# A change to a kernel

A Trainium2 kernel in raw Bass. Each change is traced through the code before it is run; then its result is given, and at the end why.

## The inputs

From the reference program:

~~~python
kernel_name = 'mk_decoder_preln_d1_seqx_r4_3c2e36'
~~~

The reference program's inputs, by name, type and shape:

~~~text
x: float32 [8, 256, 512]
ctx_2048: float32 [8, 256, 512]
mask_BxSx4224_bf0: bool [8, 256, 1056]
L0_attn_w_qkv: float32 [512, 1536]
L0_attn_w_out: float32 [512, 512]
L0_xattn_wq: float32 [512, 512]
L0_xattn_wk: float32 [512, 512]
L0_xattn_wv: float32 [512, 512]
L0_xattn_wo: float32 [512, 512]
L0_ffn_wg: float32 [512, 8]
L0_ffn_W: float32 [8, 512, 512]
L0_ffn_b: float32 [8, 512]
~~~

## The kernel

This version passes the check below. Parts that the changes do not touch are left out, as marked.

~~~python
import math
from contextlib import ExitStack
import concourse.bass as bass
from concourse import mybir
F32 = mybir.dt.float32
F32R = mybir.dt.float32r
BF16 = mybir.dt.bfloat16
F16 = mybir.dt.float16
I32 = mybir.dt.int32
U32 = mybir.dt.uint32
ALU = mybir.AluOpType
ACT = mybir.ActivationFunctionType
AX = mybir.AxisListType
P = 128
B, S, D = 8, 256, 512
DC = D // P
TB = S // P
NT = B * TB
H, HD = 16, 32
HG = P // HD
G = H // HG
E = 8
STAGED = 3
# ... lines 24 to 27 left out
def free_ap(ap, offset, dims):
    return bass.AP(tensor=ap.tensor, offset=ap.offset + offset, ap=[list(ap.ap[0])] + dims)
def wait(engine, semaphore, value):
    if not isinstance(value, int) or value > 0:
        engine.wait_ge(semaphore, value)
def batch_rows(tensor, b):
    rows = tensor[b * S:(b + 1) * S, :] if isinstance(b, int) else tensor[bass.ds(b * S, S), :]
    return rows.rearrange("(t p) n -> p t n", p=P)
def three_pass(pe_matmul, out, lhs, rhs, first=True, last=True, before_low=None):
    (lh, ll), (rh, rl) = lhs, rhs
    steps = [(a, b) for a, b in zip(lh, rh)] + [(a, b) for a, b in zip(lh, rl)] + [(a, b) for a, b in zip(ll, rh)]
    for i, (a, b) in enumerate(steps):
        if before_low and i == len(lh) + len(rl):
# ... lines 41 to 51 stand in the diff
    scale = float(HD) ** -0.5
    LN_UNIT = 15.0 * math.log(2.0)
    NPROB, NPT = HG, 2 * HG
    with ExitStack() as cx:
        sb = lambda n, s, d=F32: cx.enter_context(nc.sbuf_tensor(n, s, d))
        ps = lambda n, s: cx.enter_context(nc.psum_tensor(n, s, F32))
# ... lines 58 to 68 stand in the diff
        nmax, shift = sb("nmax", [P, H, TB]), sb("shift", [P, H, TB])
        prob = sb("prob", [P, NPROB, 3 * P])
        p_part = sb("p_part", [P, NPROB, 2, 3 * P], F16)
        pt = sb("pt", [P, NPT, 2 * 3, P], F16)
        rsum, rinv = sb("rsum", [P, G, TB, HG]), sb("rinv", [P, G, TB, HG])
        rinv_wide = [sb(f"rinv_wide{i}", [P, TB, HG, HD]) for i in range(2)]
        o_sb = [sb(f"a_o_sb{i}", [P, S]) for i in range(2)]
        ot_hi, ot_lo = experts.place(6, S, D)
        raw = [stage[i][:] for i in (0, 1, 2, 0)]
        ctx_raw = stage[0][:, 2:4, :]
        ctx_t_raw = stage[0][:, 0:2, :].rearrange("p a n -> p (a n)").rearrange("p (c s) -> p c s", c=DC)
        job_ps = [ps(f"a_job{i}", [P, D]) for i in range(3)]
        s_ps = [ps(f"a_s{i}", [P, TB, S]) for i in range(HG)]
# ... lines 82 to 89 left out
        job_done, job_hi, job_ev = sem("a_job_done"), sem("a_job_hi"), sem("a_job_ev")
# ... lines 91 to 96 left out
        on_done, ot_hi_done, ot_done = sem("on_done"), sem("ot_hi_done"), sem("ot_done")
# ... lines 98 to 123 left out
        def next_piece(i):
            hi, lo = views["qkv"[i // DC]]
            cols = slice(i % DC * P, (i % DC + 1) * P)
            return hi[:, :, cols], lo[:, :, cols], stage[i // DC][:, :, cols]
        def wait_next_split(engine, count):
            wait(engine, next_split[0], (count + 1) // 2)
            wait(engine, next_split[1], count // 2)
        def next_low(engine, i):
            hi, lo, src = next_piece(i)
            engine.wait_ge(next_hi, i + 1)
            engine.tensor_tensor(lo, src, hi.bitcast(F32), ALU.subtract).then_inc(next_split[i % 2], 1)
        def first_ctx(i):
            if i == 0:
                hi, lo = views["kt"]
                return hi[:, :, 0:S], lo[:, :, 0:S], ctx_t_raw
            hi, lo = views["values"]
# ... lines 140 to 201 left out
        def parts_of(j, n):
            b, i = bank(j), int(j[1])
            if crossed(j, n):
                kind, i = crossed(j, n)[0], int(crossed(j, n)[1])
                hi, lo = views[{"q": "qt", "k": "kt", "v": "values"}[kind]]
# ... lines 207 to 213 left out
            hi, lo = q_part if j[0] == "q" else k_part
# ... lines 215 to 217 left out
        def _(sp):
            sp.dma_start(xin[:], batch_rows(x, 0)).then_inc(x0_in, 16)
            chunks = lambda w: w.rearrange("(c p) n -> p c n", p=P)
# ... lines 221 to 236 left out
            def slot(n, h):
# ... lines 238 to 279 left out
        def _(pool):
# ... lines 281 to 291 left out
            def v_lower_parts(j, n):
                i, half, before = int(j[1]), v_half(j), v_at(j, n)
# ... lines 294 to 307 left out
            def value_weights(i, piece):
                hi, lo, src = w_piece(piece)
# ... lines 310 to 313 left out
            def slot(n, h):
# ... lines 315 to 365 left out
        def _(act):
# ... lines 367 to 393 left out
            def slot(n, h):
                e = head_at(h, 0, n)
                if e is not None:
                    g, j = divmod(e, HG)
                    act.wait_ge(shift_done, n * H + h + 1)
                    for q, cols in ((0, slice(0, P)), (1, slice(P, 3 * P))):
                        a = nc.scalar.activation(prob[:, e % NPROB, cols], prob[:, e % NPROB, cols], ACT.Exp, scale=-1.0,
                                                 bias=shift[:, e, q:q + 1], accum_out=rsum[:, g, q, j:j + 1])
# ... lines 402 to 438 left out
        def _(pe):
            def job(j, n):
                b, i = bank(j), int(j[1])
                toks = slice(i * P, (i + 1) * P)
                chunks = range(DC)
# ... lines 444 to 471 left out
                elif j[0] in "uw":
                    hi, lo, _ = w_piece(j[0])
# ... lines 474 to 481 left out
                else:
                    hi, lo, _ = w_piece(j)
# ... lines 484 to 487 left out
            def scores(g, n):
# ... lines 489 to 491 left out
                products = ((0, 0), (0, 1), (1, 0))
                for q in range(TB):
                    for a, z in products:
                        for j in range(HG):
                            rows = slice(j * HD, (j + 1) * HD)
# ... lines 497 to 531 left out
            def slot(n, h):
# ... lines 533 to 550 left out
        def _(dve):
# ... lines 552 to 570 left out
            def split_lo(piece):
                dve.wait_ge(w_split_hi, PIECES.index(piece) + 1)
                hi, lo, src = w_piece(piece)
                nc.vector.tensor_tensor(lo, src, hi.bitcast(F32), ALU.subtract).then_inc(w_split, 1)
            def evac(j, n):
                if j in LATE:
                    dve.wait_ge(job_done, job_at(j, n) + 1)
                    dve.wait_ge(xr_in, 16 * n)
                    rows = xr[:, int(j[1]), :]
# ... lines 580 to 584 left out
                hi, lo, src = parts_of(j, n)
# ... lines 586 to 597 left out
            def slot(n, h):
                s = head_at(h, 0, n)
                if s is not None:
                    dve.wait_ge(s_done, n * H + (s // HG + 1) * HG)
                    wait(dve, p_done, n * H + h - NPROB + 1)
# ... lines 603 to 610 left out
                if t is not None:
                    dve.wait_ge(p_hi_done, n * H + h - LO_LAG + 1)
                    nc.vector.tensor_tensor(p_part[:, t % NPROB, 1, :], prob[:, t % NPROB, :], p_part[:, t % NPROB, 0, :],
                                            ALU.subtract).then_inc(p_done, 1)
# ... lines 615 to 632 left out
                if i is not None:
                    hi, lo, src = first_ctx(i)
                    dve.wait_ge(ctx_hi, i + 1)
                    nc.vector.tensor_tensor(lo, src, hi.bitcast(F32), ALU.subtract).then_inc(ctx_split, 1)
# ... lines 637 to 642 left out
            for h in range(H):
                slot(0, h)
            with dve.Fori(1, B - 2) as n:
                for h in range(H):
                    slot(n, h)
            for n in (B - 2, B - 1, B):
                for h in range(H if n < B else H + LO_JOB_LAG):
                    slot(n, h)
class Routing:
    SLOTS_OF = B * S
    ROWS = E * SLOTS_OF + (E + 3) * P
    STEPS = 9
    def __init__(self, nc, cx):
        sb = lambda n, s, d=F32: cx.enter_context(nc.sbuf_tensor("r_" + n, s, d))
        sem = lambda n: cx.enter_context(nc.semaphore("r_" + n))
        self.table = nc.dram_tensor("slots", [self.ROWS, 2], I32).ap()
        self.logits = sb("logits", [P, TB, E])
        self.lmax, self.diff, self.eq = sb("lmax", [P, TB]), sb("diff", [P, TB, E]), sb("eq", [P, TB, E])
        self.ex, self.gsum = sb("ex", [P, TB, E]), sb("gsum", [P, TB])
        self.rank_i, self.rank = sb("rank_i", [P, E], I32), sb("rank", [P, E])
        self.best, self.onehot = sb("best", [P, TB]), sb("onehot", [P, TB, E], BF16)
        self.before, self.ones = sb("before", [P, P], BF16), sb("ones", [P, P], BF16)
        self.next_i, self.next = sb("next_i", [P, E], I32), sb("next", [P, E])
        self.place, self.slot, self.slot_i = sb("place", [P, TB, E]), sb("slot", [P, TB]), sb("slot_i", [P, TB], U32)
        self.entry = sb("entry", [P, TB, 2], I32)
        self.token = sb("token", [P, TB])
        self.ranks_ps = cx.enter_context(nc.psum_tensor("r_ranks", [P, TB + 1, E], F32))
        self.consts, self.token_done, self.entries_in = sem("consts"), sem("token_done"), sem("entries_in")
        self.step, self.diff_done, self.ex_done = sem("step"), sem("diff_done"), sem("ex_done")
        self.onehot_done, self.gate_done = sem("onehot_done"), sem("gate_done")
        self.ranks_done, self.slot_done = sem("ranks_done"), sem("slot_done")
    CONSTS = 8
    def constants(self, nc, pool):
        nc.gpsimd.memset(self.before[:], 1.0).then_inc(self.consts, 1)
        nc.gpsimd.memset(self.ones[:], 1.0).then_inc(self.consts, 1)
        nc.gpsimd.iota(self.rank_i[:], pattern=[[-1, E]], base=E, channel_multiplier=0).then_inc(self.consts, 1)
        nc.gpsimd.iota(self.next_i[:], pattern=[[self.SLOTS_OF, E]], base=0, channel_multiplier=0).then_inc(self.consts, 1)
        nc.gpsimd.iota(self.entry[:, :, 0], pattern=[[P, TB]], base=0, channel_multiplier=1).then_inc(self.token_done, 1)
        pool.wait_ge(self.consts, 4)
        pool.wait_ge(self.token_done, 1)
        nc.gpsimd.tensor_copy(self.rank[:], self.rank_i[:]).then_inc(self.consts, 1)
        nc.gpsimd.tensor_copy(self.next[:], self.next_i[:]).then_inc(self.consts, 1)
# ... lines 685 to 687 left out
    def choose(self, nc, dve, n):
        done = n * self.STEPS
        over_e = lambda t: free_ap(t, 0, [[1, TB], [0, E]])
        nc.vector.tensor_reduce(self.lmax[:], self.logits[:], AX.X, ALU.max).then_inc(self.step, 1)
        dve.wait_ge(self.step, done + 1)
        nc.vector.tensor_tensor(self.diff[:], self.logits[:], over_e(self.lmax[:]), ALU.subtract).then_inc(self.diff_done, 1)
        nc.vector.tensor_tensor(self.eq[:], self.logits[:], over_e(self.lmax[:]), ALU.is_equal).then_inc(self.step, 1)
        dve.wait_ge(self.step, done + 2)
        nc.vector.tensor_tensor(self.eq[:], self.eq[:], free_ap(self.rank[:], 0, [[0, TB], [1, E]]), ALU.mult)\
            .then_inc(self.step, 1)
        dve.wait_ge(self.step, done + 3)
        nc.vector.tensor_reduce(self.best[:], self.eq[:], AX.X, ALU.max).then_inc(self.step, 1)
        dve.wait_ge(self.step, done + 4)
        nc.vector.tensor_tensor(self.onehot[:], self.eq[:], over_e(self.best[:]), ALU.is_equal).then_inc(self.onehot_done, 1)
    def gates(self, nc, dve, n):
        done = n * self.STEPS
        dve.wait_ge(self.ex_done, n + 1)
        nc.vector.tensor_reduce(self.gsum[:], self.ex[:], AX.X, ALU.add).then_inc(self.step, 1)
        dve.wait_ge(self.step, done + 5)
        dve.wait_ge(self.token_done, n + 1)
        nc.vector.reciprocal(self.entry[:, :, 1].bitcast(F32), self.gsum[:]).then_inc(self.gate_done, 1)
    def exponentials(self, nc, act, n):
        act.wait_ge(self.diff_done, n + 1)
        nc.scalar.activation(self.ex[:], self.diff[:], ACT.Exp).then_inc(self.ex_done, 1)
    def count(self, nc, pe, n):
        pe.wait_ge(self.onehot_done, n + 1)
        out, oh = self.ranks_ps, self.onehot
        nc.tensor.matmul(out[:, 0, :], self.before[:], oh[:, 0, :], start=True, stop=True)
        for t in range(TB):
            nc.tensor.matmul(out[:, t + 1, :], self.ones[:], oh[:, 0, :], start=True, stop=False)
            m = nc.tensor.matmul(out[:, t + 1, :], (self.before if t + 1 < TB else self.ones)[:], oh[:, 1, :],
                                 start=False, stop=True)
        m.then_inc(self.ranks_done, 1)
    assert TB == 2
    def place_tokens(self, nc, dve, n):
        done = n * self.STEPS
        dve.wait_ge(self.ranks_done, n + 1)
        nc.vector.tensor_tensor(self.place[:], self.ranks_ps[:, 0:TB, :], free_ap(self.next[:], 0, [[0, TB], [1, E]]),
                                ALU.add).then_inc(self.step, 1)
        dve.wait_ge(self.step, done + 6)
        nc.vector.tensor_tensor(self.place[:], self.place[:], self.onehot[:], ALU.mult).then_inc(self.step, 1)
        nc.vector.tensor_tensor(self.next[:], self.next[:], self.ranks_ps[:, TB, :], ALU.add).then_inc(self.step, 1)
        dve.wait_ge(self.step, done + 8)
        nc.vector.tensor_reduce(self.slot[:], self.place[:], AX.X, ALU.add).then_inc(self.step, 1)
        dve.wait_ge(self.step, done + 9)
        nc.vector.tensor_copy(self.slot_i[:], self.slot[:]).then_inc(self.slot_done, 1)
    def store_entries(self, nc, pool, tick, n):
        pool.wait_ge(self.gate_done, n + 1)
        pool.wait_ge(self.slot_done, n + 1)
        pool.sem_inc(tick, 1)
        for t in range(TB):
            pool.indirect_dma_start(self.table, bass.IndirectOffsetOnAxis(ap=self.slot_i[:, t:t + 1], axis=0),
                                    self.entry[:, t, :], None).then_inc(self.entries_in, 16)
    def next_tokens(self, nc, pool, tick, n):
        pool.wait_ge(self.entries_in, (n + 1) * 16 * TB)
        pool.sem_inc(tick, 1)
        nc.gpsimd.tensor_scalar(self.token[:], self.token[:], float(S), None, ALU.add).then_inc(self.consts, 1)
        pool.wait_ge(self.consts, n + self.CONSTS + 1)
        pool.sem_inc(tick, 1)
        nc.gpsimd.tensor_copy(self.entry[:, :, 0], self.token[:]).then_inc(self.token_done, 1)
class Blocks:
    COUNT = NT + E - 1
    AHEAD, LOOK = 4, 3
    RX = 6
# ... lines 752 to 754 left out
    def __init__(self, nc, cx, x2n, stage):
        sb = lambda n, s, d=F32: cx.enter_context(nc.sbuf_tensor("k_" + n, s, d))
        sem = lambda n: cx.enter_context(nc.semaphore("k_" + n))
        self.x2n, self.stage = x2n, stage
        columns = self.COUNT + self.LOOK
        self.upto = sb("upto", [P, E, E])
        self.full_i, self.full = sb("full_i", [P, NT], I32), sb("full", [P, NT])
        self.block_i, self.block_no = sb("block_i", [P, columns], I32), sb("block_no", [P, columns])
        self.first_i, self.first = sb("first_i", [P, E], I32), sb("first", [P, E])
        self.number, self.over = sb("number", [P, E]), sb("over", [P, E, NT])
        self.blocks, self.cum, self.end = sb("blocks", [P, E]), sb("cum", [P, E, E]), sb("end", [P, E])
        self.reach, self.known = sb("reach", [P, 1 + E]), sb("known", [P, E])
        self.skip, self.more, self.base = sb("skip", [P, E - 1]), sb("more", [P, E - 1]), sb("base", [P, self.REST])
        self.past, self.at = sb("past", [P, self.REST, E]), sb("at", [P, self.REST, E - 1])
        self.at_sum, self.owner = sb("at_sum", [P, self.REST]), sb("owner", [P, self.REST])
        self.at_i, self.owner_i = sb("at_i", [P, columns], I32), sb("owner_i", [P, columns], I32)
        self.tab, self.gather_no = sb("tab", [P, columns, 2], I32), sb("gather_no", [P, self.RX, 1], U32)
        self.consts, self.step = sem("consts"), sem("step")
        self.known_done, self.at_done, self.owner_done = sem("known_done"), sem("at_done"), sem("owner_done")
        self.tab_in, self.rows_in = ([sem(f"{n}{i}") for i in range(self.RX)] for n in ("tab_in", "rows_in"))
        self.first_no_done = sem("first_no_done")
        self.steps = 0
# ... lines 777 to 790 left out
    def then(self, dve, instruction):
        self.steps += 1
        instruction.then_inc(self.step, 1)
        dve.wait_ge(self.step, self.steps)
# ... lines 795 to 845 left out
    def entries(self, sp, table, i, k):
# ... lines 847 to 851 left out
        place = self.tab[:, m, :] if isinstance(m, int) else self.tab[:, bass.ds(m, 1), :].rearrange("p o c -> p (o c)")
        sp.dma_start(place, table[bass.ds(row, P), :]).then_inc(self.tab_in[k % self.RX], 16)
    def rows(self, k, columns):
        place, part = divmod(k % self.RX, self.RX // STAGED)
        first_column = part * 2 * D
        return self.stage[place][:].rearrange("p c n -> p (c n)")[:, first_column + columns.start:
                                                                  first_column + columns.stop]
    def gather(self, pool, tick, k, batches):
        pool.sem_inc(tick, 1)
        pool.indirect_dma_start(self.rows(k, slice(0, 2 * D)), None, self.x2n[0:batches * S, :],
                                bass.IndirectOffsetOnAxis(ap=self.gather_no[:, k % self.RX, :], axis=0),
                                bounds_check=batches * S - 1, oob_is_err=False).then_inc(self.rows_in[k % self.RX], 16)
    def first_gather(self, nc, pool, tick, experts, k):
        if k % (self.RX // STAGED) == 0:
            experts.wait_split(pool, experts.last_in(k // (self.RX // STAGED)))
        pool.wait_ge(self.tab_in[k], 16)
        nc.gpsimd.tensor_copy(self.gather_no[:, k, :], self.tab[:, k, 0:1]).then_inc(self.first_no_done, 1)
# ... lines 869 to 910 stand in the diff
    RING = 7
    KEYS = 2 * S
    KC = KEYS // P
    with ExitStack() as cx:
        sb = lambda n, s, d=F32: cx.enter_context(nc.sbuf_tensor("b_" + n, s, d))
        sem = lambda n: cx.enter_context(nc.semaphore("b_" + n))
        wo_raw = bias_sb[:, 0:DC * D].rearrange("p (c n) -> p c n", c=DC)
        views = cross_views(experts)
        wt_hi, wt_lo = ({n: views[n][part] for n in CROSS_PLACES} for part in range(2))
        (kt_hi, kt_lo), (xt_hi, xt_lo), (qt_hi, qt_lo) = views["kt"], views["xt"], views["qt"]
        (v_hi, v_lo), (pt_hi, pt_lo), (ot_hi, ot_lo) = views["values"], views["pt"], views["ot"]
        wg_sb = sb("wg", [P, DC, E])
        flat = stage[CONTEXTS][:].rearrange("p c n -> p (c n)")
        cin = flat[:, 0:TB * D].rearrange("p (t n) -> p t n", t=TB)
        cin_t = flat[:, TB * D:].rearrange("p (c n) -> p c n", c=DC)
# ... lines 926 to 930 left out
        prob = sb("prob", [P, TB, KEYS])
# ... lines 932 to 936 left out
        ring = [cx.enter_context(nc.psum_tensor(f"b_bank{i}", [P, D], F32)) for i in range(RING)]
# ... lines 938 to 944 left out
        job_done, job_hi, job_ev = sem("job_done"), sem("job_hi"), sem("job_ev")
# ... lines 946 to 951 left out
        LAST = "s0 s1 p0 p1 o0 o1 o2 o3 y0 y1 Y0 l0 Y1 l1".split()
# ... lines 953 to 956 left out
        def count(j, n, kind):
            return n * len(kind(ORDER)) + kind(order(n)).index(j)
        done_at = lambda j, n: count(j, n, list) + 1
        ev_at = lambda j, n: count(j, n, ev_jobs) + 1
# ... lines 961 to 965 left out
        def bank(j, n):
            return ring[order(n).index(j) % RING]
        def parts_of(j, n):
            b, i = bank(j, n), int(j[-1])
            toks = slice(i * P, (i + 1) * P)
            chunked = b[:, :].rearrange("p (c n) -> p c n", c=DC)
# ... lines 972 to 975 left out
            return {"X": lambda: (xt_hi[:, :, toks], xt_lo[:, :, toks], chunked),
# ... lines 977 to 979 left out
                    "p": lambda: (pt_hi[:, 2 * i:2 * i + 2, :], pt_lo[:, 2 * i:2 * i + 2, :],
                                  b[:, :].rearrange("p (c n) -> p c n", c=2)),
# ... lines 982 to 993 stand in the diff
            load_ctx_t(1)
            sp.dma_start(wo_raw, chunks(wo)).then_inc(wo_in, 16)
            sp.dma_start(cin, batch_rows(ctx, 1)).then_inc(c_in, 16)
            sp.wait_ge(x1_out, 16 * (B - 1))
            sp.dma_start(xin[:], batch_rows(x1, 2)).then_inc(x_in, 16)
# ... lines 999 to 1008 stand in the diff
                        sp.wait_ge(xn_ready, n * TB)
                        sp.dma_start(xin[:], batch_rows(x1, n + 2)).then_inc(x_in, 16)
# ... lines 1011 to 1014 left out
                sp.wait_ge(job_ev, ev_at("y1", n))
                sp.dma_start(batch_rows(x2n[:, 0:D], n), x2_sb[:]).then_inc(x2_out, 16)
                if more:
                    sp.dma_start(xr[:], batch_rows(x1, n + 1)).then_inc(xr_in, 16)
# ... lines 1019 to 1021 left out
            with sp.Fori(1, B - 2) as n:
# ... lines 1023 to 1040 stand in the diff
        def _(pool):
            nc.gpsimd.memset(expo[:], -0.5).then_inc(consts, 1)
# ... lines 1043 to 1056 left out
            nc.gpsimd.tensor_tensor(wt_lo["o"], wo_raw, wt_hi["o"].bitcast(F32), ALU.subtract).then_inc(wo_split, 1)
# ... lines 1058 to 1066 left out
                routing.next_tokens(nc, pool, tick_pool, n - 1)
            experts.low(nc.gpsimd, 0)
# ... lines 1069 to 1079 stand in the diff
            def rstd_tile(t):
                pool.wait_ge(ln3_dve, (B - 1) * 5 + 3 * (t + 1))
                nc.gpsimd.tensor_tensor(rstd[:, 1, t:t + 1], veps[:, 1, t:t + 1], expo[:, t:t + 1], ALU.pow)\
                    .then_inc(ln3_rstd, 1)
            blocks.first_gather(nc, pool, tick_pool, experts, 0)
            rstd_tile(0)
# ... lines 1086 to 1092 stand in the diff
                act.wait_ge(job_done, done_at(j, n))
                hi, _, src = parts_of(j, n)
                nc.scalar.copy(hi, src).then_inc(job_hi, 1)
            def ctx_hi(k):
                act.wait_ge(c_in, 16 * k)
                nc.scalar.copy(v_hi[:, 0:TB, :], cin).then_inc(c_hi, 1)
            def ctx_t_hi(k):
                act.wait_ge(ct_in, 16 * k)
                nc.scalar.copy(kt_hi[:, :, 0:S], cin_t).then_inc(ct_hi, 1)
            def batch(n):
                for j in order(n):
                    if j[0] == "s":
                        q = int(j[1])
                        act.wait_ge(mx_done, n * TB + q + 1)
                        nc.scalar.activation(prob[:, q, :], bank(j, n)[:, :], ACT.Exp, scale=scale,
                                             bias=nmax[:, q:q + 1], accum_out=rsum[:, q:q + 1]).then_inc(ex_done, 1)
# ... lines 1109 to 1112 left out
                    for e in FREE.get((j, n), ()) if isinstance(n, int) else ():
                        experts.high(nc, act, e)
                    if j == route_after(n) and order(n) is ORDER and has_routing(n):
                        routing.exponentials(nc, act, n - 1)
                    if j == "o3" and order(n) is ORDER:
# ... lines 1118 to 1121 left out
                batch(n)
            batch(B - 2)
# ... lines 1124 to 1130 stand in the diff
            def wait_bank(j, n):
                before = order(n).index(j) - RING
# ... lines 1133 to 1142 left out
                else:
                    pe.wait_ge(job_ev, ev_at(last, of))
            def job(j, n):
# ... lines 1146 to 1148 left out
                rows = slice(i * P, (i + 1) * P)
                chunks = range(DC)
                if j[0] in "XY":
                    if j == "X0":
                        wait(pe, xn_ready, n * TB)
# ... lines 1154 to 1158 left out
                elif j[0] in "qk":
                    if j == "q0":
                        pe.wait_ge(job_ev, ev_at("X1", n))
# ... lines 1162 to 1168 left out
                elif j[0] == "s":
                    if i == 0 and not (isinstance(n, int) and n == 0):
                        pe.wait_ge(job_ev, ev_at("k3", n - 1))
# ... lines 1172 to 1183 left out
                elif j[0] == "o":
                    if i == 0:
                        pe.wait_ge(job_ev, ev_at("p1", n))
                        wait(pe, c_split, n)
# ... lines 1188 to 1191 left out
                elif j[0] == "y":
# ... lines 1193 to 1196 left out
                    hi, lo = (last_ot_hi, last_ot_lo) if order(n) is LAST else (ot_hi, ot_lo)
# ... lines 1198 to 1222 left out
        def _(dve):
# ... lines 1224 to 1243 left out
            def lo_part(j, n):
                dve.wait_ge(job_hi, hi_at(j, n))
                hi, lo, src = parts_of(j, n)
                nc.vector.tensor_tensor(lo, src, hi.bitcast(F32), ALU.subtract).then_inc(job_ev, 1)
# ... lines 1248 to 1262 left out
            def add_output(j, n):
                i = int(j[1])
                if i == 0:
                    dve.wait_ge(xr_in, 16 * (n + 1))
                    wait(dve, x2_out, 16 * n)
                    dve.wait_ge(rinv_done, n + 1)
                dve.wait_ge(job_done, done_at(j, n))
                nc.vector.scalar_tensor_tensor(x2_sb[:, i, :], bank(j, n)[:, :], rinv[:, i:i + 1], xr[:, i, :],
                                               ALU.mult, ALU.add).then_inc(job_ev, 1)
            def move_rows(j, n):
                dve.wait_ge(job_done, done_at(j, n))
                nc.vector.tensor_copy(xt3[:, :, int(j[1]) * P:(int(j[1]) + 1) * P],
                                      bank(j, n)[:, :].rearrange("p (c n) -> p c n", c=DC)).then_inc(job_ev, 1)
            def move_logits(j, n):
                dve.wait_ge(job_done, done_at(j, n))
                nc.vector.tensor_copy(routing.logits[:, int(j[1]), :], bank(j, n)[:, 0:E]).then_inc(job_ev, 1)
            def batch(n):
                of = {"s": scores_max, "y": add_output, "Y": move_rows, "l": move_logits}
                for j in order(n):
                    of.get(j[0], lo_part)(j, n)
                    if j == route_after(n) and has_routing(n):
                        dve.wait_ge(job_ev, ev_at("l1", n - 1))
# ... lines 1285 to 1295 left out
                    if j == "y1":
                        dve.wait_ge(job_ev, ev_at("y1", n))
                        dve.sem_inc(tick, 1)
                        norm_stats(1, n, x2_sb, ln3_dve)
                    if j == "k1":
                        wait(dve, xn3_out, 16 * n)
# ... lines 1302 to 1305 left out
            def tile_stats(t, n):
                first = n * 5 + 3 * t
                dve.wait_ge(job_ev, ev_at(f"y{t}", n))
# ... lines 1309 to 1314 left out
                nc.vector.tensor_scalar(veps[:, 1, t:t + 1], mv[:, 1, t, 1:2], EPS, None, ALU.add).then_inc(ln3_dve, 1)
            def tile_apply(t, n):
                if t == 0:
                    wait(dve, xn3_out, 16 * n)
                dve.wait_ge(ln3_rstd, n + 1 + t)
                nc.vector.tensor_scalar(xn3_sb[:, t, :], x2_sb[:, t, :], mv[:, 1, t, 0:1], rstd[:, 1, t:t + 1],
                                        ALU.subtract, ALU.mult).then_inc(xn3_ready, 1)
            def last_batch(n):
                dve.wait_ge(job_ev, ev_at("l1", n - 1))
                dve.sem_inc(tick, 1)
# ... lines 1325 to 1357 stand in the diff
            dve.wait_ge(routing.consts, Routing.CONSTS)
            with dve.Fori(1, B - 2) as n:
# ... lines 1360 to 1362 left out
            products.dve(dve)
class Products:
    N = B * S
    BLOCKS, AHEAD, LOOK, RX, KNOWN = Blocks.COUNT, Blocks.AHEAD, Blocks.LOOK, Blocks.RX, Blocks.KNOWN
# ... lines 1367 to 1373 left out
    def __init__(self, nc, cx, ident, routing, blocks, experts, x2n_out, bias_sb, bias_in, out):
        sb = lambda n, s, d=F32: cx.enter_context(nc.sbuf_tensor("c_" + n, s, d))
        sem = lambda n: cx.enter_context(nc.semaphore("c_" + n))
        self.nc, self.ident, self.routing, self.blocks, self.experts = nc, ident, routing, blocks, experts
        self.x2n_out, self.bias_sb, self.bias_in, self.out = x2n_out, bias_sb, bias_in, out
        self.xt_hi, self.xt_lo = sb("xt_hi", [P, 2, D], F32R), sb("xt_lo", [P, 2, D], F32R)
        self.scatter_no = sb("scatter_no", [P, self.RX, 1], U32)
        self.out_done = [sem(f"out_done{i}") for i in range(self.RX)]
        self.tick_pool, self.tick_act = sem("tick_pool"), sem("tick_act")
        self.gather_no_done, self.scatter_no_done = sem("gather_no_done"), sem("scatter_no_done")
        self.t_done, self.xt_hi_done, self.xt_done = sem("t_done"), sem("xt_hi_done"), sem("xt_done")
        self.y_done, self.bias_done, self.fin_done = sem("y_done"), sem("bias_done"), sem("fin_done")
    def take(self, banks, y_sb):
        self.t_ps, self.y_ps, self.y_sb = banks[0:2], banks[2:4], y_sb
# ... lines 1388 to 1395 left out
    def sync(self, sp):
        routing, blocks = self.routing, self.blocks
        BLOCKS, LOOK, RX, KNOWN = self.BLOCKS, self.LOOK, self.RX, self.KNOWN
# ... lines 1399 to 1406 left out
    def pool(self, pool):
        nc, routing, blocks, experts = self.nc, self.routing, self.blocks, self.experts
        BLOCKS, AHEAD, RX, KNOWN, BEHIND, YB, N = self.BLOCKS, self.AHEAD, self.RX, self.KNOWN, self.BEHIND, self.YB, self.N
# ... lines 1410 to 1416 left out
        def gather(i, k):
            m = number_of(i, k)
            if isinstance(i, int) and k % (RX // STAGED) == 0:
                experts.wait_split(pool, experts.last_in(k // (RX // STAGED)))
# ... lines 1421 to 1434 left out
        def step(i, k):
# ... lines 1436 to 1444 left out
    def act(self, act):
        nc, routing, blocks = self.nc, self.routing, self.blocks
        BLOCKS, AHEAD, LOOK, RX = self.BLOCKS, self.AHEAD, self.LOOK, self.RX
# ... lines 1448 to 1452 left out
        def gather_numbers(i, k):
            act.wait_ge(tab_in[k % RX], (turn(i, k) + 1) * 16)
            act.sem_inc(tick_act, 1)
            nc.scalar.copy(gather_no[:, k % RX, :], column(tab, i, k, 0)).then_inc(gather_no_done, 1)
        def scatter_numbers(i, k):
            nc.scalar.copy(scatter_no[:, k % RX, :], column(tab, i, k, 0)).then_inc(scatter_no_done, 1)
        def step(i, k):
            m = number_of(i, k)
            act.wait_ge(t_done, m + 1)
            nc.scalar.copy(xt_hi[:, k % 2, :], t_ps[k % 2][:, :]).then_inc(xt_hi_done, 1)
# ... lines 1463 to 1468 left out
    def pe(self, pe):
        nc, ident, routing, blocks, experts = self.nc, self.ident, self.routing, self.blocks, self.experts
        BLOCKS, RX, KNOWN = self.BLOCKS, self.RX, self.KNOWN
        number_of, turn, rows, rows_in, owner_i = blocks.number_of, blocks.turn, blocks.rows, blocks.rows_in, blocks.owner_i
# ... lines 1473 to 1475 left out
        def transposes(i, k):
# ... lines 1477 to 1480 left out
            for c in range(DC):
                t = nc.tensor.transpose(t_ps[k % 2][:, c * P:(c + 1) * P],
                                        rows(k, slice(D + c * P, D + (c + 1) * P)), ident[:])
            t.then_inc(t_done, 1)
        def product(i, k):
            m = number_of(i, k)
            if k == KNOWN:
                pe.wait_ge(blocks.owner_done, 1)
# ... lines 1489 to 1494 stand in the diff
                           ([xt_hi[:, k % 2, c * P:(c + 1) * P] for c in range(DC)],
                            [xt_lo[:, k % 2, c * P:(c + 1) * P] for c in range(DC)]),
                           ([wt_hi[:, c, bass.ds(e * D, D)] for c in range(DC)],
                            [wt_lo[:, c, bass.ds(e * D, D)] for c in range(DC)]))
            y.then_inc(y_done, 1)
        def step(i, k):
# ... lines 1501 to 1508 stand in the diff
        product(0, BLOCKS - 1)
    def dve(self, dve):
        nc, routing, blocks, experts = self.nc, self.routing, self.blocks, self.experts
        BLOCKS, RX, KNOWN, YB = self.BLOCKS, self.RX, self.KNOWN, self.YB
        number_of, turn, rows, owner_i = blocks.number_of, blocks.turn, blocks.rows, blocks.owner_i
        column, tab, bias_sb, bias_in, out_done = self.column, blocks.tab, self.bias_sb, self.bias_in, self.out_done
# ... lines 1515 to 1520 stand in the diff
                dve.wait_ge(blocks.owner_done, 1)
            e = dve.value_load(owner_i[0:1, bass.ds(m, 1)] if not isinstance(m, int) else owner_i[0:1, m:m + 1],
                               min_val=0, max_val=E - 1)
# ... lines 1524 to 1530 stand in the diff
            dve.wait_ge(bias_done, m + 1)
            gate = column(tab, i, k, 1).bitcast(F32)
            nc.vector.scalar_tensor_tensor(y_sb[k % YB], y_sb[k % YB], gate, rows(k, slice(0, D)),
                                           ALU.mult, ALU.add).then_inc(fin_done, 1)
        def step(i, k):
            m = number_of(i, k)
# ... lines 1537 to 1542 stand in the diff
                finish(i, k - 1)
        self.blocks_loop(dve, step)
        finish(0, BLOCKS - 1)
def program(nc, x, ctx, ctx_t, w_qkv, w_out, wq, wk, wv, wo, wg, w, bias, out):
    with ExitStack() as cx:
        ident = cx.enter_context(nc.sbuf_tensor("ident", [P, P], F32))
        x1 = nc.dram_tensor("x1", [B * S, D], F32).ap()
        x2n = nc.dram_tensor("x2n", [B * S, 2 * D], F32).ap()
        stage_tensor = lambda i: cx.enter_context(nc.sbuf_tensor(f"stage{i}", [P, DC, D], F32))
        stage = [stage_tensor(i) for i in range(STAGED)]
        sem = lambda n: cx.enter_context(nc.semaphore(n))
        x1_out, x1_last_out, x2n_out = sem("x1_out"), sem("x1_last_out"), (sem("x2_out"), sem("xn3_out"))
# ... lines 1555 to 1561 stand in the diff
        blocks = Blocks(nc, cx, x2n, stage)
        bias_sb, bias_in = cx.enter_context(nc.sbuf_tensor("bias_sb", [P, E * D], F32)), sem("bias_in")
        experts.add_stages(bias_sb)
        x2_sb, xn3_sb = rows_tensor("x2_sb"), rows_tensor("xn3_sb")
        products = Products(nc, cx, ident, routing, blocks, experts, x2n_out, bias_sb, bias_in, out)
        cross_attention(nc, ident, routing, blocks, products, x1, x1_out, x1_last_out, ctx, ctx_t, wo, wg,
                        x2n, x2n_out, xin, xr, xn, x2_sb, xn3_sb, bias, bias_sb, bias_in, stage, w, experts)
def kernel(x, ctx_2048, mask_BxSx4224_bf0, L0_attn_w_qkv, L0_attn_w_out, L0_xattn_wq, L0_xattn_wk, L0_xattn_wv,
# ... lines 1570 to 1573 left out
    rows = lambda t: np.ascontiguousarray(np.asarray(t).reshape(B * S, D))
# ... lines 1575 to 1587 left out
~~~

## The check

Each version is built for the chip and then run in the instruction-level simulator with its race detector on. The run must end, and the outputs must be finite and agree with the reference within bounds. A version can fail by a data race, a semaphore race, a deadlock, NaN or inf, wrong values, a read of memory that it has not written, or a refusal by the build. The simulator fills memory that was never written with NaN and refuses most reads of bytes that still belong to an earlier tile. The race detector takes semaphore waits and drains, with what follows from them, as order. Queue order serves between TensorE's matmuls and transposes, except in the row-tile case below; on another engine it does not order a compute instruction's write after an earlier compute instruction's read, whatever the distance. It also counts as data races, when nothing orders them, two engines on one PSUM bank and 32-partition quadrant, reads included; two matmuls from different row tiles of one tiling mode into one bank and quadrant; and two Pool instructions in which different Q7 cores both read or both write the same 16 partitions, the cores being counted from each operand's start partition. A wait on an engine's compute instruction covers its earlier compute instructions. Most reads of SBUF or PSUM bytes last written under another tensor's name are refused, padding included.

## Change 1, to the kernel above

~~~diff
--- before.py
+++ after.py
@@ -41,11 +41,11 @@
             before_low()
         ins = pe_matmul(out, a, b, start=first and i == 0, stop=last and i == len(steps) - 1)
     return ins
-CROSS_PLACES = {"q": 0, "k": 1, "v": 2, "o": 6}
+CROSS_PLACES = {"q": 0, "k": 1, "v": 2, "o": 7}
 def cross_views(experts):
     views = {n: experts.place(e) for n, e in CROSS_PLACES.items()}
     views.update(kt=experts.place(3), xt=experts.place(4, 0, S), qt=experts.place(4, S, D), values=experts.place(5),
-                 pt=experts.place(7, 0, S), ot=experts.place(7, S, D))
+                 pt=experts.place(6, 0, S), ot=experts.place(6, S, D))
     return views
 def self_attention(nc, ident, x, w_qkv, w_out, x1, xin, xr, xn, x1_out, x1_last_out, stage, stage_in, next_weights,
                    ctx, ctx_t, experts):
@@ -58,11 +58,11 @@
         sem = lambda n: cx.enter_context(nc.semaphore(n))
         views = cross_views(experts)
         w_hi, w_lo = zip(*(experts.place(e) for e in (3, 2, 5)))
-        wo_hi, wo_lo = experts.place(7)
+        wo_hi, wo_lo = experts.place(6)
         stats, mv = sb("a_stats", [P, TB, 6]), sb("a_mv", [P, TB, 2])
         veps, rstd, expo = sb("a_veps", [P, TB]), sb("a_rstd", [P, TB]), sb("a_expo", [P, TB])
         xt_hi, xt_lo = views["xt"]
-        q_part, k_part = experts.place(4, S, D), experts.place(6, 0, S)
+        q_part, k_part = experts.place(4, S, D), experts.place(7, 0, S)
         v_part = [sb(f"v_part{i}", [P, TB, D], BF16) for i in range(3)]
         v_rest = sb("v_rest", [P, 2 * TB, D // 2])
         mask = sb("mask", [P, 2 * P])
@@ -869,42 +869,49 @@
         pool.wait_ge(self.first_no_done, k + 1)
         self.gather(pool, tick, k, B - 1)
 class ExpertWeights:
-    BUFFER = (0, 1, 4, 3, 2, 0, 2, 1)
-    HIGH_ORDER = (0, 1, 2, 4, 3, 5, 7, 6)
-    def __init__(self, nc, cx, stage):
+    BUFFER = (0, 1, 0, 1, 2, 3, 4, 2)
+    def __init__(self, nc, cx, stage, xin, xn):
         sb = lambda n: cx.enter_context(nc.sbuf_tensor(n, [P, DC, E * D], F32R))
         sem = lambda n: cx.enter_context(nc.semaphore("e_" + n))
-        self.hi, self.lo, self.stage = sb("w_hi"), sb("w_lo"), [t[:] for t in stage]
-        self.hi_done = sem("hi_done")
+        self.hi, self.lo = sb("w_hi"), sb("w_lo")
+        self.stage, self.rows = [[t[:]] for t in stage], [xin[:], xn[:]]
+        self.hi_done, self.split = sem("hi_done"), sem("split")
         self.loaded = [sem(f"in{i}") for i in range(max(self.BUFFER) + 1)]
-        self.split = [sem(f"split{i}") for i in range(max(self.BUFFER) + 1)]
     def add_stages(self, bias_sb):
-        self.stage += [bias_sb[:, i * DC * D:(i + 1) * DC * D].rearrange("p (c n) -> p c n", c=DC) for i in range(2)]
+        self.stage += [[bias_sb[:, 0:DC * D].rearrange("p (c n) -> p c n", c=DC)], self.rows]
     def place(self, e, start=0, stop=D):
         return [t[:, :, e * D + start:e * D + stop] for t in (self.hi, self.lo)]
     def earlier(self, e):
-        return self.BUFFER[:e].count(self.BUFFER[e])
+        return [i for i in range(e) if self.BUFFER[i] == self.BUFFER[e]]
+    def parts(self, e):
+        parts = self.stage[self.BUFFER[e]]
+        size = DC // len(parts)
+        return [(part, slice(i * size, (i + 1) * size)) for i, part in enumerate(parts)]
     def load(self, sp, w, e):
-        b = self.BUFFER[e]
-        wait(sp, self.split[b], self.earlier(e) * DC)
-        sp.dma_start(self.stage[b], w[e].rearrange("(c p) n -> p c n", p=P)).then_inc(self.loaded[b], 16)
+        if self.earlier(e):
+            self.wait_split(sp, self.earlier(e)[-1])
+        for part, chunks in self.parts(e):
+            sp.dma_start(part, w[e][chunks.start * P:chunks.stop * P, :].rearrange("(c p) n -> p c n", p=P))\
+                .then_inc(self.loaded[self.BUFFER[e]], 16)
     def high(self, nc, act, e):
-        act.wait_ge(self.loaded[self.BUFFER[e]], 16 * (self.earlier(e) + 1))
-        nc.scalar.copy(self.place(e)[0], self.stage[self.BUFFER[e]]).then_inc(self.hi_done, 1)
+        loads = sum(len(self.parts(i)) for i in self.earlier(e) + [e])
+        act.wait_ge(self.loaded[self.BUFFER[e]], 16 * loads)
+        for part, chunks in self.parts(e):
+            m = nc.scalar.copy(self.place(e)[0][:, chunks, :], part)
+        m.then_inc(self.hi_done, 1)
     def low(self, engine, e, pieces=range(DC)):
         hi, lo = self.place(e)
-        b = self.BUFFER[e]
-        engine.wait_ge(self.hi_done, self.HIGH_ORDER.index(e) + 1)
+        engine.wait_ge(self.hi_done, e + 1)
+        if e and pieces[0] == 0:
+            self.wait_split(engine, e - 1)
         for c in pieces:
-            engine.tensor_tensor(lo[:, c, :], self.stage[b][:, c, :], hi[:, c, :].bitcast(F32), ALU.subtract)\
-                .then_inc(self.split[b], 1)
+            part, chunks = next(p for p in self.parts(e) if c in range(p[1].start, p[1].stop))
+            engine.tensor_tensor(lo[:, c, :], part[:, c - chunks.start, :], hi[:, c, :].bitcast(F32), ALU.subtract)\
+                .then_inc(self.split, 1)
     def wait_split(self, engine, e):
-        engine.wait_ge(self.split[self.BUFFER[e]], DC * (self.earlier(e) + 1))
+        engine.wait_ge(self.split, e * DC + DC)
     def last_in(self, b):
         return max(e for e in range(E) if self.BUFFER[e] == b)
-    def all_split(self, engine):
-        for b in range(len(self.split)):
-            self.wait_split(engine, self.last_in(b))
 def cross_attention(nc, ident, routing, blocks, products, x1, x1_out, x1_last_out, ctx, ctx_t, wo, wg,
                     x2n, x2n_out, xin, xr, xn, x2_sb, xn3_sb, bias, bias_sb, bias_in, stage, w, experts):
     scale = float(D) ** -0.5
@@ -982,12 +989,17 @@
                     "o": lambda: (ot_hi[:, i, :], ot_lo[:, i, :], b[:, 0:S])}[j[0]]()
         last_ot_hi, last_ot_lo = ((t[:].rearrange("p k n -> p (k n)")).rearrange("p (c n) -> p c n", c=DC)
                                   for t in (products.xt_hi, products.xt_lo))
-        products.take(ring, (xin[:, 0, :], xin[:, 1, :], xn[:, 0, :]))
+        products.take(ring, (xr[:, 0, :], xr[:, 1, :], prob[:, 0, :]))
         block = cx.enter_context(nc.Block())
         @block.sync
         def _(sp):
             chunks = lambda t: t.rearrange("(c p) n -> p c n", p=P)
             channels = lambda b: ctx_t[b * D:(b + 1) * D, :] if isinstance(b, int) else ctx_t[bass.ds(b * D, D), :]
+            half = E * D // 2
+            def load_bias(i):
+                sp.dma_start(bias_sb[:, i * half:(i + 1) * half],
+                             bass.AP(tensor=bias.tensor, offset=bias.offset + i * half, ap=[[0, P], [1, half]]))\
+                    .then_inc(bias_in, 16)
             load_ctx_t = lambda b: sp.dma_start(cin_t, chunks(channels(b))).then_inc(ct_in, 16)
             sp.wait_ge(unused_done, 2)
             sp.dma_start(routing.table.rearrange("(p k) c -> p k c", p=P), unused).then_inc(init_in, 16)
@@ -999,10 +1011,11 @@
             sp.wait_ge(x1_last_out, 16)
             sp.dma_start(xr[:], batch_rows(x1, 0)).then_inc(xr_in, 16)
             sp.dma_start(wg_sb[:], chunks(wg)).then_inc(wg_in, 16)
-            for e in (0, 1, 2):
+            for e in (0, 1):
                 experts.load(sp, w, e)
             sp.wait_ge(wo_split, 2)
-            experts.load(sp, w, 3)
+            experts.load(sp, w, 5)
+            load_bias(1)
             def batch(n, more, load):
                 if load:
                     if not (isinstance(n, int) and n == 0):
@@ -1023,18 +1036,19 @@
                 batch(n, True, True)
             sp.wait_ge(ct_split, B - 1)
             sp.wait_ge(c_split, B - 1)
-            experts.load(sp, w, 4)
+            for e in (4, 2):
+                experts.load(sp, w, e)
+            sp.wait_ge(job_ev, ev_at("X1", B - 2))
+            experts.load(sp, w, 6)
             batch(B - 2, True, False)
-            for e in (5, 7, 6):
+            for e in (3, 7):
                 experts.load(sp, w, e)
             sp.wait_ge(blocks.known_done, 2)
             sp.wait_ge(routing.entries_in, 16 * TB * (B - 1))
             for k in range(Blocks.KNOWN):
                 blocks.entries(sp, routing.table, 0, k)
-            for e in (2, 3):
-                experts.wait_split(sp, e)
-            sp.dma_start(bias_sb[:], bass.AP(tensor=bias.tensor, offset=bias.offset, ap=[[0, P], [1, E * D]]))\
-                .then_inc(bias_in, 16)
+            experts.wait_split(sp, 5)
+            load_bias(0)
             batch(B - 1, False, False)
             products.sync(sp)
         @block.gpsimd
@@ -1069,11 +1083,9 @@
             rstd_ln3(B - 2)
             routing.store_entries(nc, pool, tick_pool, B - 3)
             experts.low(nc.gpsimd, 1)
+            experts.low(nc.gpsimd, 2)
             routing.next_tokens(nc, pool, tick_pool, B - 3)
-            experts.low(nc.gpsimd, 2)
             routing.store_entries(nc, pool, tick_pool, B - 2)
-            for e in (4, 3):
-                experts.low(nc.gpsimd, e)
             routing.next_tokens(nc, pool, tick_pool, B - 2)
             for stored in x2n_out:
                 pool.wait_ge(stored, 16 * (B - 1))
@@ -1086,7 +1098,7 @@
             blocks.first_gather(nc, pool, tick_pool, experts, 1)
             rstd_tile(1)
             products.pool(pool)
-        FREE = {("q3", B - 2): (0,), ("k3", B - 2): (1,), ("v1", B - 2): (2,), ("p1", B - 1): (4, 3), ("o3", B - 1): (5, 7)}
+        FREE = {("q3", B - 2): (0,), ("k3", B - 2): (1,), ("v1", B - 2): (2,), ("p1", B - 1): (3, 4), ("o3", B - 1): (5, 6)}
         @block.scalar
         def _(act):
             def hi_part(j, n):
@@ -1124,7 +1136,7 @@
             routing.exponentials(nc, act, B - 2)
             batch(B - 1)
             act.wait_ge(job_done, done_at("y1", B - 1))
-            experts.high(nc, act, 6)
+            experts.high(nc, act, 7)
             products.act(act)
         @block.tensor
         def _(pe):
@@ -1325,33 +1337,37 @@
                 routing.choose(nc, dve, n - 1)
                 scores_max("s0", n)
                 scores_max("s1", n)
-                routing.gates(nc, dve, n - 1)
                 lo_part("p0", n)
                 lo_part("p1", n)
                 routing.place_tokens(nc, dve, n - 1)
+                routing.gates(nc, dve, n - 1)
                 nc.vector.reciprocal(rinv[:], rsum[:]).then_inc(rinv_done, 1)
+                lo_part("o0", n)
+                experts.low(nc.vector, 3, (0, 1))
+                lo_part("o1", n)
+                experts.low(nc.vector, 3, (2, 3))
+                lo_part("o2", n)
+                experts.low(nc.vector, 4, (0, 1))
+                lo_part("o3", n)
                 blocks.known_blocks(nc, dve, routing)
-                for j in ("o0", "o1", "o2", "o3"):
-                    lo_part(j, n)
-                experts.low(nc.vector, 5)
                 add_output("y0", n)
                 tile_stats(0, n)
-                experts.low(nc.vector, 7, (0, 1))
-                tile_apply(0, n)
+                experts.low(nc.vector, 4, (2, 3))
                 add_output("y1", n)
                 tile_stats(1, n)
+                tile_apply(0, n)
+                experts.low(nc.vector, 5, (0,))
+                tile_apply(1, n)
                 move_rows("Y0", n)
-                tile_apply(1, n)
-                experts.low(nc.vector, 7, (2,))
+                experts.low(nc.vector, 5, (1,))
                 move_logits("l0", n)
                 move_rows("Y1", n)
-                experts.low(nc.vector, 7, (3,))
-                experts.low(nc.vector, 6, (0,))
+                experts.low(nc.vector, 5, (2, 3))
                 move_logits("l1", n)
                 dve.wait_ge(job_ev, ev_at("l1", n))
                 dve.sem_inc(tick, 1)
                 routing.choose(nc, dve, n)
-                experts.low(nc.vector, 6, (1, 2, 3))
+                experts.low(nc.vector, 6, (0, 1))
                 routing.gates(nc, dve, n)
                 routing.place_tokens(nc, dve, n)
             batch(0)
@@ -1489,6 +1505,7 @@
             e = pe.value_load(owner_i[0:1, bass.ds(m, 1)] if not isinstance(m, int) else owner_i[0:1, m:m + 1],
                               min_val=0, max_val=E - 1)
             pe.wait_ge(xt_done, m + 1)
+            pe.wait_ge(experts.split, e * DC + DC)
             if k >= 2:
                 pe.wait_ge(bias_done, m - 1)
             y = three_pass(nc.tensor.matmul, y_ps[k % 2][:, :],
@@ -1501,8 +1518,6 @@
             transposes(i, k)
             if isinstance(i, int) and k == 0:
                 routing.count(nc, pe, B - 1)
-            if isinstance(i, int) and k == 1:
-                experts.all_split(pe)
             if k >= 1:
                 product(i, k - 1)
         self.blocks_loop(pe, step)
@@ -1515,6 +1530,7 @@
         t_ps, y_ps, y_sb, xt_hi, xt_lo = self.t_ps, self.y_ps, self.y_sb, self.xt_hi, self.xt_lo
         xt_hi_done, xt_done, y_done, bias_done, fin_done = (self.xt_hi_done, self.xt_done, self.y_done, self.bias_done,
                                                             self.fin_done)
+        LOWS = {0: (6, (2, 3)), 2: (7, (0, 1)), 3: (7, (2, 3))}
         def finish(i, k):
             m = number_of(i, k)
             if k == KNOWN:
@@ -1524,7 +1540,7 @@
             if k >= YB:
                 dve.wait_ge(out_done[(k - YB) % RX], (turn(i, k - YB) + 1) * 16)
             if isinstance(i, int) and k == 0:
-                dve.wait_ge(bias_in, 16)
+                dve.wait_ge(bias_in, 32)
             dve.wait_ge(y_done, m + 1)
             nc.vector.tensor_tensor(y_sb[k % YB], y_ps[k % 2][:, :], bias_sb[:, bass.ds(e * D, D)], ALU.add)\
                 .then_inc(bias_done, 1)
@@ -1537,6 +1553,8 @@
             dve.wait_ge(xt_hi_done, m + 1)
             nc.vector.tensor_tensor(xt_lo[:, k % 2, :], t_ps[k % 2][:, :], xt_hi[:, k % 2, :].bitcast(F32),
                                     ALU.subtract).then_inc(xt_done, 1)
+            if isinstance(i, int) and k in LOWS:
+                experts.low(nc.vector, *LOWS[k])
             if isinstance(i, int) and k == 1:
                 blocks.other_blocks(nc, dve, routing)
             if k >= 1:
@@ -1555,7 +1573,7 @@
         rows_tensor = lambda n: cx.enter_context(nc.sbuf_tensor(n, [P, TB, D], F32))
         xin, xr, xn = rows_tensor("xin"), rows_tensor("xr"), rows_tensor("xn")
         stage_in = [sem(f"stage_in{i}") for i in range(STAGED)]
-        experts = ExpertWeights(nc, cx, stage)
+        experts = ExpertWeights(nc, cx, stage, xin, xn)
         self_attention(nc, ident, x, w_qkv, w_out, x1, xin, xr, xn, x1_out, x1_last_out, stage, stage_in, (wq, wk, wv),
                        ctx, ctx_t, experts)
         routing = Routing(nc, cx)
~~~

### Trace

1. Hunks in order.
- CROSS_PLACES and cross_views: cross "o" moves from place 6 to 7; cross pt and ot move from place 7 to 6.
- self_attention: wo_hi/wo_lo go from place 7 to 6; k_part goes from place(6, 0, S) to place(7, 0, S).
- ExpertWeights: new BUFFER, one `split` semaphore, buffer 4 made of xin and xn, experts in numeric order.
- cross_attention take(): y_sb becomes xr[0], xr[1], prob[0].
- sync: bias in two halves, loads 0, 1, 5, 4, 2, 6, 3, 7.
- gpsimd: lows 0, 1, 2 only. scalar: FREE gives (3, 4) and (5, 6); high 7 last.
- vector: lows 3 to 6 spread over the last batch, gates after place_tokens.
- Products: PE waits `split` per block; LOWS on DVE; bias_in 32; all_split removed.
- program: xin and xn passed in.

2. Places in w_hi/w_lo of self-attention's own operands, listed after the change: w_hi from 3, 2, 5; wo on 6, columns 0:512 of every chunk; q_part on 4, S:D; k_part on 7, 0:S; xt on 4, 0:S. One more name takes a place there: `ot_hi, ot_lo = experts.place(6, S, D)`. It stands outside all hunks. Question: does it meet wo? `place` returns `t[:, :, e * D + start:e * D + stop]`, so ot is columns 6*512+256 to 6*512+512 = 3328:3584 of each of the 4 chunks. wo, `wo_hi, wo_lo = experts.place(6)`, is columns 3072:3584 of the same tensors. They overlap in columns 256:512 of wo, hi and lo both. Before the change wo was at 3584:4096, and 6 held k_part (0:S) and ot (S:D), disjoint. So a conflict is introduced here.

3. Is it live? The self-attention output projection multiplies ot by the whole wo for every batch; `job_ps` banks are [P, D], 512 outputs wide. ot is produced anew for each of the 8 batches (`ot_hi_done`, `ot_done`), while the weights are split once (`wo_split`). If wo is split first, ot of batch 0 replaces the upper half of wo, and the x1 columns 256:512 become products with attention outputs in place of weights. If ot comes first, the wo split destroys ot of batch 0, and the next batch's ot destroys wo. Either order gives wrong x1 for nearly all tokens. Values stay finite, since both operands are ordinary numbers, and LayerNorm follows.

4. Would a race be reported before that? Later batches: a write of ot for n+1 must already follow the matmuls that read ot of n, and those are the ones that read wo, so the wo reads are ordered too. The first ot write against the wo split is a write pair; the engines and waits of the split's high part and of the ot split are in left-out lines. Pool writes the low part (`out_weights`), ahead of much later work in its queue, and a wait on a later compute instruction of an engine covers that one. A race there is possible, not shown.

5. Cross side of the swap. Cross wo at 7 meets only self-attention's k_part, written in the earlier phase. Cross pt/ot on 6 are written in the cross phase. high(6) runs at ("o3", B-1): pt is last read by the o jobs, ot by y of B-2, because LAST takes `last_ot_hi`. high(7) waits `done_at("y1", B - 1)`, after the last read of wo. That side is consistent.

6. Semaphore `split`. Pool: low 0 to 4, low 1 to 8, low 2 to 12. DVE low 3 waits 12, reaches 16; low 4 waits 16, reaches 20; low 5 reaches 24; 6 (0, 1) reaches 26, then LOWS[0] gives 28; LOWS[2], LOWS[3] give 30 and 32. `wait_split(engine, e - 1)` chains the engines, so each threshold has one producer set. High order is 0, 1, 2, 3, 4, 5, 6, 7, matching `e + 1`.

7. Loads and cycles on SP. load(2) waits split 4, that is low 0, needing high 0 after q3 of B-2. That batch's x rows were prefetched by batch B-3, so SP's batch(B-2) is not needed first. load(6) writes xin and xn after X1 of B-2 is evacuated; LAST has no X job, and no further x row is loaded, so both are free. load(7) waits split 20: DVE low 4 (2, 3) follows y0, which needs xr and x2_out from SP's batch(B-2), already issued. tile_apply(0), which needs the Pool's rstd_tile(0) after tab_in[0], comes after low 4. wait_split(5) follows the entries loads, so the Pool can proceed. No cycle shows.

8. Loaded counts: buffers 0, 1, 2 wait 16 then 32; buffer 4 gets two DMAs and waits 32, the complete sum. The DMA page of the Trainium skill says only the full increment means all data landed, which this respects. Bias halves are 2048 columns each; half 1 does not touch wo_raw (0:2048), half 0 waits split 24, expert 5's last read. `bias_in` 32 covers both.

9. Products. Gather k = 4 waits last_in(2) = 7, split 32, which DVE step 3 gives. Steps 0 to 3 need blocks 0 to 3 only, gathered ahead (AHEAD = 4), and finish(0) to finish(2) need no out_done with three y_sb buffers. PE's `e * DC + DC` for early blocks is reached by then in ordinary routing. The new y_sb rows, xr and prob, have their last use in batch B-1, before fin work.

10. Weighing: the certain fault is the overlap of self-attention's ot with wo in place 6, columns S:D. It spoils x1 on every schedule. The unordered first write pair is only possible and would be reported as a race. The rest of the change closes on the printed lines. The forecast is finite but wrong output values, with a data race as the second choice.

Verdict before the run: it gives wrong values (chance of passing: 4 in 100).

### Result

The version failed with a data race.

~~~text
RaceCondition: Single-core race (core 0)
WRITE(w_lo) without proper synchronization with prior op READ(w_lo) which is PE instruction #698, but this WRITE is only synchronized with PE instructions through #640.
Prior Instruction I-2726 :  PE Matmult out=[dt.float32@a_job1_set:[[512, 128], [1, 512]]] in=[dt.float32r@w_lo_set+15360:[[16384, 128], [1, 512]], dt.float32r@w_hi_set+15616:[[16384, 128], [1, 128]]] start_tensor_calc=False stop_tensor_calc=False tile_size=(128, 128) tile_position=(0, 0) 
Current Instruction I-801 :  PL TensorTensor out=[dt.float32r@w_lo_set+15616:[[16384, 128], [1, 256]]] in=[dt.float32@a_o_sb1_set:[[256, 128], [1, 256]], dt.float32@w_hi_set+15616:[[16384, 128], [1, 256]]] op=AluOpType.subtract  update:S[ot_done]++1
~~~

## Trying a fix

Step 2 found it: `w_lo` +15616 is place 6, chunk 1, column 256, so Pool I-801 writes `ot_lo` into wo, read by PE I-2726. Self-attention's ot must move to free place 7. Separately, `place_tokens` before `gates` reaches only `done + 5`, then waits for `done + 6`.

~~~diff
--- before.py
+++ after.py
@@ -74,5 +74,5 @@
         rinv_wide = [sb(f"rinv_wide{i}", [P, TB, HG, HD]) for i in range(2)]
         o_sb = [sb(f"a_o_sb{i}", [P, S]) for i in range(2)]
-        ot_hi, ot_lo = experts.place(6, S, D)
+        ot_hi, ot_lo = experts.place(7, S, D)
         raw = [stage[i][:] for i in (0, 1, 2, 0)]
         ctx_raw = stage[0][:, 2:4, :]
@@ -1340,6 +1340,6 @@
                 lo_part("p0", n)
                 lo_part("p1", n)
+                routing.gates(nc, dve, n - 1)
                 routing.place_tokens(nc, dve, n - 1)
-                routing.gates(nc, dve, n - 1)
                 nc.vector.reciprocal(rinv[:], rsum[:]).then_inc(rinv_done, 1)
                 lo_part("o0", n)
~~~

Place 7 then holds `k_part` in 0:S and ot in S:D, while wo keeps place 6 alone, so the exchange of places is complete and no space is added. With `gates` first, its reduction supplies count `done + 5` and `place_tokens` continues to `done + 9`, as its waits expect. Cross-attention's wo and pt meet the same kinds of earlier users as before. The remaining risk is the new load and split order, partly on left-out lines. Chance of passing: 82 in 100.

The patched version passed the check.

The passing run confirms that both edits together suffice; neither ran alone, so the `gates` fault rests on the count, and no chip ran the patched version. Separating ot from wo cures the race without added order. The order swap gives up the moved `gates` call; the rest of the change stays. "chunk 1" in the cause is false: 15616 = 3 * 4096 + 6 * 512 + 256, chunk 3.

## Why change 1 failed

The deciding rule is the check's: a write must be synchronized with an earlier read by another engine. Before the change the names stood on different places and shared no bytes, so no such order was needed. `three_pass` reads the low weights before it calls `before_low()`, by design ahead of the need for `ot_lo`. The Trainium skill's architecture page calls unsynced access a real hazard. A chip would be harmed: the code overwrites weights whatever the timing (not run).

The second rule is that a queue cannot wait for an increment that stands later on the same queue. The original order of `gates` and `place_tokens` protected that count.

The trace in hindsight. Steps 2 and 3 found the overlap, and the lost weights remain a consequence (not run); the patched version does not have it. Step 4 stopped short: "so the wo reads are ordered too" holds for the next batch's write, but the step tested no write of the same batch. Within one batch, the printed `before_low` test lets PE read `wo_lo` before `ot_lo` is complete, so read and write are free to meet. The output job's call of `three_pass` stands in left-out lines, so this use of `before_low` is inferred; the message agrees, since its prior read multiplies `ot_hi` by `wo_lo` and its write is the one that raises `ot_done`. Step 10 then ranked a value fault, judged only at the end of a run, above a race reported on the way.

Step 7's "No cycle shows" is also false. No step counted `routing.step` for the moved `gates`: by the printed code DVE stops in `place_tokens` (never shown by a run; the race came first). Step 10's "The rest of the change closes on the printed lines" is false for the same reason.

To carry over. When a buffer is moved to another slice of a shared tensor, list every other name placed on that slice, and test each overlap within one iteration as well as across iterations, especially where a pass deliberately starts before one operand's low part is ready. When a call is moved, recount the shared semaphore it increments.
